# A change to a kernel

A Trainium2 kernel in raw Bass. Each change is traced through the code before it is run; then its result is given, and at the end why.

## The inputs

The reference program's inputs, by name, type and shape:

~~~text
x: float32 [2, 1024, 256]
ctx_1024: float32 [2, 77, 256]
L0_xattn_ln1_w: float32 [256]
L0_xattn_ln1_b: float32 [256]
L0_xattn_ln2_w: float32 [256]
L0_xattn_ln2_b: float32 [256]
L0_xattn_Wq: float32 [256, 1024]
L0_xattn_Wkv: float32 [256, 2048]
L0_xattn_Wo: float32 [1024, 256]
L0_ffn_Wr: float32 [8, 256]
L0_ffn_br: float32 [8]
L0_ffn_W1: float32 [8, 1024, 256]
L0_ffn_b1: float32 [8, 1024]
L0_ffn_W2: float32 [8, 256, 1024]
L0_ffn_b2: float32 [8, 256]
L0_ffn_gamma: float32 [256]
L0_ffn_beta: float32 [256]
L1_xattn_Wq: float32 [256, 256]
L1_xattn_bq: float32 [256]
L1_xattn_Wk: float32 [256, 256]
L1_xattn_bk: float32 [256]
L1_xattn_Wv: float32 [256, 256]
L1_xattn_bv: float32 [256]
L1_xattn_Wo: float32 [256, 256]
L1_xattn_bo: float32 [256]
L1_ffn_Wr: float32 [256, 8]
L1_ffn_router_bias: float32 [8]
L1_ffn_Wg: float32 [4, 256, 128]
L1_ffn_Wu: float32 [4, 256, 128]
L1_ffn_Wd: float32 [4, 128, 256]
L1_ffn_conv_w: float32 [4, 1, 256]
L1_ffn_conv_b: float32 [256]
~~~

## The kernel

This version passes the check below. Parts that the changes do not touch are left out, as marked.

~~~python
from contextlib import ExitStack
import concourse.bass as bass
from concourse import mybir
P = 128
ALU = mybir.AluOpType
ACT = mybir.ActivationFunctionType
AX = mybir.AxisListType
F32 = mybir.dt.float32
F32R = mybir.dt.float32r
U32 = mybir.dt.uint32
BF16 = mybir.dt.bfloat16
F16 = mybir.dt.float16
RMAX = bass.bass_isa.ReduceOp.max
B, T, D = 2, 1024, 256
S = 77
SP = S + 1
NC = D // P
NT = B * T // P
TB = T // P
HD = 64
PAIRS = 1024 // P
KT = TB + 1
NK = T + SP
NKP = NK + 2
HALF = 512
# ... lines 26 to 28 left out
AHEAD = 3
# ... lines 30 to 33 left out
E0, F0 = 8, 1024
FC = F0 // P
GR = B * T // HALF
E1, EM = 8, 4
# ... lines 38 to 43 stand in the diff
            watt, bqk1, bvo1, wgu, wd, convw, convb, out):
    stack = ExitStack()
    with stack:
        def sb(name, shape, dt=F32):
            return stack.enter_context(nc.sbuf_tensor(name, shape, dt))
        def sem(name):
            return stack.enter_context(nc.semaphore(name))
        ps = stack.enter_context(nc.psum_tensor("ps", [P, 8, HALF], F32))
# ... lines 52 to 55 left out
        pv_bank = ps[:, 7, 0:4 * (HD + 1)].rearrange("p (q d) -> p q d", q=4)
        X = sb("X", [P, NT, D])
        with ExitStack() as early:
            Y = early.enter_context(nc.sbuf_tensor("Y", [P, NT, D], F32))
        wv = {k: sb("wv_" + k, [P, NC, KT * P - P], F32R) for k in "hl"}
        ident = sb("ident", [P, P])
# ... lines 62 to 64 left out
        zeros = sb("zeros", [P, 1])
        st0 = ExitStack()
        def sb0(name, shape, dt=F32):
            return st0.enter_context(nc.sbuf_tensor(name, shape, dt))
        C = sb0("C", [P, B, D])
# ... lines 70 to 76 left out
        Q = {k: sb0("Q_" + k, [P, T], F32R) for k in "hl"}
        K = {k: sb0("K_" + k, [P, NKP], F32R) for k in "hl"}
# ... lines 79 to 85 left out
        AT = sb0("AT", [P, TB, P])
        with ExitStack() as early:
            wv_raw = early.enter_context(nc.sbuf_tensor("wv_raw", [P, NC, KT * P - P], F32))
        ATT = {k: sb0("ATT_" + k, [P, T], F32R) for k in "hl"}
        bounds = sb0("bounds", [P, 2])
        bound = sb0("bound", [P, 2])
        vs = sb0("vs", [P, 4])
        rsum = sb0("rsum", [P, 4])
# ... lines 94 to 97 left out
        XT = {k: sb("XT_" + k, [P, NC, B, PAD + T], F32R) for k in "hl"}
# ... lines 99 to 102 left out
        logits = sb("logits", [P, NT, E0])
        top = sb("top", [P, NT, 8])
        topi = sb("topi", [P, NT, 8], U32)
        topf = sb("topf", [P, NT, 2])
# ... lines 107 to 119 stand in the diff
        w2s = {k: sb1("w2_" + k, [P, 2, FC, D], F32R) for k in "hl"}
        hf = sb1("hf", [P, 2, HALF])
        hs = {k: sb1("h_" + k, [P, 4, HALF], F32R) for k in "hl"}
        st1.close()
        st2 = ExitStack()
        def sb2(name, shape, dt=F32):
            return st2.enter_context(nc.sbuf_tensor(name, shape, dt))
        C1 = sb2("C1", [P, B, D])
        CT = {k: sb2("CT_" + k, [P, NC, B, SP], F32R) for k in "hl"}
        wa_raw = sb2("wa_raw", [P, 4, NC, D])
        wa = {k: sb2("wa_" + k, [P, 4, NC, D], F32R) for k in "hl"}
        bqk = sb2("bqk", [P, 2, NC])
        bvo_raw = sb2("bvo_raw", [1, 2, D])
        bvo = {k: sb2("bvo_" + k, [1, 2, D], F32R) for k in "hl"}
        ones_row = sb2("ones_row", [1, P], F32R)
# ... lines 135 to 150 stand in the diff
        st3 = ExitStack()
        def sb3(name, shape, dt=F32):
            return st3.enter_context(nc.sbuf_tensor(name, shape, dt))
# ... lines 154 to 169 left out
        s_const = sem("constants_ready")
# ... lines 171 to 196 left out
        s_rec = sem("sums_inverted")
        s_norm = sem("attention_normalised")
        s_out = sem("output_written")
        s_in1 = sem("expert_inputs_loaded")
        s_xn = sem("tokens_normalised")
# ... lines 202 to 215 left out
        s_hf = sem("hidden_bank_free")
        s_hlo = sem("hidden_lo_ready")
        s_down = sem("hidden_used")
# ... lines 219 to 237 stand in the diff
        s_conv = sem("convolution_bank_full")
        s_convfree = sem("convolution_bank_free")
        s_gu = sem("gate_and_up_full")
# ... lines 241 to 247 left out
        s_ones = sem("layer1_constants_ready")
        def flat4(t):
            return t[:].rearrange("p a b c -> p (a b c)")
        def flat(t):
            return t[:] if len(t.shape) == 2 else t[:].rearrange(
                "p a b -> p (a b)" if len(t.shape) == 3 else "p a b c -> p (a b c)")
        chain = [0]
        def link(dve, ins):
            chain[0] += 1
            ins.then_inc(s_dve, 1)
            dve.wait_ge(s_dve, chain[0])
        lns = [0]
        def normalise(dve, src, dst, n, last=None):
# ... lines 261 to 282 left out
        def rstds(pool, k, n):
            pool.wait_ge(s_var, k)
            nc.gpsimd.tensor_tensor(ln_tmp[:, 4, 0:n], ln_tmp[:, 3, 0:n], nhalf[:, 0:n],
                                    ALU.pow).then_inc(s_rstd, 1)
# ... lines 287 to 299 left out
        def turns(eng, emit, batch=None, flush=None):
            for b in range(B):
# ... lines 302 to 306 left out
                if flush:
                    flush(b, jobs_before(b, PAIRS) if b + 1 < B else jobs_before(b, PAIRS - 1) + AWJOBS,
                          casts_before(b, PAIRS) if b + 1 < B else casts_before(b, PAIRS - 1) + 2)
        ATT0_JOBS = jobs_before(1, PAIRS - 1) + 2 * AWJOBS
        tbank = [ps[:, 6, :], ps[:, 7, :]]
        TJOBS = [(c, b, h) for b in range(B) for h in range(2) for c in range(NC)]
# ... lines 313 to 319 stand in the diff
        M1_AT, M1_MAX, M1_T = 1, 9, 10
        QK_AT, M0_AT, M0_MAX, M0_T = 14, 20, 28, 29
        WQK_AT, WO_SPLIT_AT = 4, 14
        UNITS = GR * FC
# ... lines 324 to 333 left out
        def _(sp):
            sp.wait_ge(s_zero, 1)
            sp.dma_start(C[0:S], ctx.rearrange("b s d -> s b d")).then_inc(s_in, 16)
# ... lines 337 to 381 left out
            for dst, src in ((wr_raw, wr), (rb, rbias.partition_broadcast(P)), (b2s, b2),
                             (gbs, gb.partition_broadcast(P))):
                sp.dma_start(dst[:], src).then_inc(s_in1, 16)
# ... lines 385 to 396 left out
            with sp.Fori(0, E0 // 2 - 1) as i:
                for k in range(2):
                    e = 2 * i + 2 + k
# ... lines 400 to 433 stand in the diff
            for g in range(GR):
                sp.wait_ge(s_acc1, 4 * EM * (g + 1))
                sp.dma_start(out[g // 2, HALF * (g % 2):HALF * (g % 2) + HALF].rearrange("(t p) d -> p t d", p=P),
                             X[:, 4 * g:4 * g + 4, :]).then_inc(s_out, 16)
            sp.wait_ge(s_out, 16 * GR)
        @block.gpsimd
        def _(pool):
            nc.gpsimd.memset(C[:], 0.0).then_inc(s_zero, 1)
            nc.gpsimd.memset(nhalf[:], -0.5).then_inc(s_const, 1)
            nc.gpsimd.memset(ident[:], 0.0).then_inc(s_const, 1)
            nc.gpsimd.memset(zeros[:], 0.0).then_inc(s_const, 1)
            nc.gpsimd.memset(V["h"][:, :, :, HD:HD + 1], 1.0).then_inc(s_const, 1)
            nc.gpsimd.memset(V["l"][:, :, :, HD:HD + 1], 0.0).then_inc(s_const, 1)
            pool.wait_ge(s_const, 7)
            nc.gpsimd.affine_select(out=ident[:], in_=ident[:], compare_op=ALU.not_equal, fill=1.0, base=0,
                                    pattern=[[-1, P]], channel_multiplier=1).then_inc(s_const, 1)
# ... lines 450 to 491 left out
            def split_part(raw, hi, lo, done, n):
                nc.gpsimd.tensor_tensor(hi, raw, zeros[:, 0:1].to_broadcast([P, raw.shape[1]]), ALU.add).then_inc(done, 1)
                pool.wait_ge(done, 2 * n + 1)
                nc.gpsimd.tensor_tensor(lo, raw, hi.bitcast(F32), ALU.subtract).then_inc(done, 1)
# ... lines 496 to 505 left out
            def expert(e, k, i, more):
                for u in range(UNITS):
                    n = UNITS * e + u
                    pool.wait_ge(s_hf, n + 1 + 2)
                    nc.gpsimd.tensor_tensor(hs["l"][:, u % 4], hf[:, u % 2], hs["h"][:, u % 4].bitcast(F32),
                                            ALU.subtract).then_inc(s_hlo, 1)
                    if more and u in SPLIT_AFTER:
                        next_chunk(e, 1 - k, SPLIT_AFTER[u])
            def next_chunk(e, place, j):
# ... lines 515 to 517 left out
                    pool.wait_ge(s_down, UNITS * e + 4)
                if f == 0:
# ... lines 520 to 552 stand in the diff
            split_part(wgu_raw[:].rearrange("p e a c n -> p (e a c n)"),
                       wgus["h"][:].rearrange("p e a c n -> p (e a c n)"),
                       wgus["l"][:].rearrange("p e a c n -> p (e a c n)"), s_w3, 0)
            split_part(flat(wd_raw), flat(wds["h"]), flat(wds["l"]), s_w3, 1)
            for n in range(GR * EM):
                pool.wait_ge(s_ghi, n + 1)
                nc.gpsimd.tensor_tensor(gs["l"][:, n % 3], gated[:, n % 2], gs["h"][:, n % 3].bitcast(F32),
                                        ALU.subtract).then_inc(s_glo, 1)
        @block.scalar
        def _(act):
            act.wait_ge(s_in, 16 * 7)
            for k, (b, c, h) in enumerate(LATJOBS):
# ... lines 565 to 567 left out
                nc.scalar.activation(lat["h"][:, b, c, HALF * h:HALF * h + n], shared[k % 2][:, 0:n], ACT.Identity,
                                     bias=lnp[:, w + 1, c:c + 1], scale=lnp[:, w, c:c + 1]).then_inc(s_lat_hi, 1)
            def round_qk(j, job, bk):
                act.wait_ge(s_job, job + 1)
                dst = (Q["h"][:, 0:HALF], Q["h"][:, HALF:T], K["h"][:, 0:HALF], K["h"][:, HALF:T], K["h"][:, T:NK])[j]
# ... lines 573 to 609 left out
            def flush(b, job, cast):
                for j in range(2):
                    act.wait_ge(s_job, job + j + 1)
                    nc.scalar.copy(ATT["h"][:, HALF * j:HALF * j + HALF], shared[(job + j) % 2]).then_inc(s_cast, 1)
            turns(act, turn, next_batch, flush)
            def transposed_hi(z):
                for k, (c, b, h) in enumerate(TJOBS):
                    act.wait_ge(s_tj, (0, 20, 28)[z] + k + 1)
                    nc.scalar.copy(XT["h"][:, c, b, PAD + HALF * h:PAD + HALF * h + HALF], tbank[k % 2]).then_inc(s_thi, 1)
            transposed_hi(0)
            act.wait_ge(s_rexp_in, 1)
            nc.scalar.activation(rw[:, 1, :], rw[:, 0, :], ACT.Exp).then_inc(s_rexp, 1)
            act.wait_ge(s_in1, 16 * 4)
            def expert(e, k, i, more):
                act.wait_ge(s_b1e[k], 16 * i + 16)
                for u in range(UNITS):
                    n = UNITS * e + u
                    act.wait_ge(s_up, n + 1)
                    act.wait_ge(s_down, n + 1)
# ... lines 629 to 642 stand in the diff
                                 scale=-1.0).then_inc(s_rexp, 1)
            for n in range(GR * EM):
# ... lines 645 to 651 left out
                nc.scalar.copy(gs["h"][:, n % 3], gated[:, n % 2]).then_inc(s_ghi, 1)
        @block.vector
        def _(dve):
# ... lines 655 to 664 left out
            nc.vector.tensor_reduce(bounds[:, 0:1], lnp[:].rearrange("p a c -> p (a c)"), AX.X, ALU.max,
                                    apply_absolute_value=True)
# ... lines 667 to 712 left out
            def values(b, job, cast):
                for j in range(VJOBS):
                    kt, half = divmod(j, 2)
# ... lines 716 to 718 left out
                    nc.vector.scalar_tensor_tensor(out=V["l"][0:m, kt, heads, 0:HD],
                                                   in0=shared[(job + j) % 2][0:m].rearrange("p (h d) -> p h d", d=HD),
                                                   scalar=vs[0:m, 0:1], in1=V["h"][0:m, kt, heads, 0:HD],
                                                   op0=ALU.mult, op1=ALU.subtract).then_inc(s_jobfree, 1)
# ... lines 723 to 728 left out
            max_join(TB)
            max_rows(0, 0)
# ... lines 731 to 742 stand in the diff
                                        ATT["h"][:, HALF * j:HALF * j + HALF].bitcast(F32), ALU.subtract) \
                    .then_inc(s_jobfree, 1)
            def add_out(b, job, j, bk, more=0):
                dve.wait_ge(s_job, job + 2 + j + 1)
                xt = X[:, TB * b + 2 * j:TB * b + 2 * j + 2, :]
# ... lines 748 to 861 left out
            def add_group(e, g):
                dve.wait_ge(s_down, UNITS * e + FC * (g + 1) + 4)
                for t in range(4):
                    yt = Y[:, 4 * g + t, :]
                    ins = nc.vector.scalar_tensor_tensor(out=yt, in0=acc_banks[g % 2][:, t * D:t * D + D],
                                                         scalar=R[:, 4 * g + t, bass.ds(e, 1)], in1=yt,
                                                         op0=ALU.mult, op1=ALU.add)
                ins.then_inc(s_accfree, 1)
# ... lines 870 to 872 left out
            dve.wait_ge(s_accfree, GR * E0 + 2)
            normalise(dve, Y, Y, NT)
            link(dve, nc.vector.tensor_tensor(Y[:], Y[:], gbs[:, 0:1, :].to_broadcast([P, NT, D]), ALU.mult))
            link(dve, nc.vector.tensor_tensor(Y[:], Y[:], gbs[:, 1:2, :].to_broadcast([P, NT, D]), ALU.add))
# ... lines 877 to 948 stand in the diff
            dve.wait_ge(s_in3, 16 * 4)
            link(dve, nc.vector.tensor_copy(cwh[:], cw[:, 0, :]))
            link(dve, nc.vector.tensor_tensor(cw[:, 1, :], cw[:, 0, :], cwh[:].bitcast(F32), ALU.subtract))
            for k in range(TAPS * NC):
                for i, u in enumerate("hl"):
                    src = cwh[:, k:k + 1].bitcast(F32) if u == "h" else cw[:, 1, k:k + 1]
                    ins = nc.vector.tensor_scalar(diag[u][:, k, :], ident[:], src, None, ALU.mult)
            ins.then_inc(s_w3d, 1)
# ... lines 957 to 1009 left out
        def _(pe):
# ... lines 1011 to 1023 left out
            def product(o, pairs, **kw):
                n = len(pairs)
                for k, (l, r) in enumerate(pairs):
                    mm = nc.tensor.matmul(o, l, r, start=(k == 0), stop=(k == n - 1), **kw)
                return mm
# ... lines 1029 to 1179 left out
            def group(u, c, g):
                return XT[u][:, c, g // 2, PAD + HALF * (g % 2):PAD + HALF * (g % 2) + HALF]
# ... lines 1182 to 1210 left out
            def down(e, k, u):
# ... lines 1212 to 1217 left out
                for t in range(4):
                    o = acc_banks[g % 2][:, t * D:t * D + D]
                    for j, (a, b) in enumerate(RANDL):
                        mm = nc.tensor.matmul(o, hs[a][:, u % 4, t * P:t * P + P], w2s[b][:, k, f, :],
                                              start=(f == 0 and j == 0 and t % 2 == 0), stop=(f == FC - 1 and j == 2),
                                              skip_group_check=True)
                mm.then_inc(s_down, 1)
# ... lines 1225 to 1230 left out
                    down(e, k, u)
            for u in range(UP_AHEAD):
                up(0, 0, u)
# ... lines 1234 to 1327 stand in the diff
                                     [(A1T[u][:, c, q], wa[v][:, 3, c, :]) for c in range(NC) for u, v in RANDL]
                                     + [(ones_row[:], bvo[u][:, 1, :]) for u in "hl"])
                    mm.then_inc(s_a1, 1)
            transposes(2)
            route(2, 1)
            def gate_up(n):
# ... lines 1334 to 1336 left out
                for a, bk in enumerate((gate_banks[n % 2], up_banks[n % 2])):
                    product(bk, [(wgus[u][:, e, a, c, :], group(v, c, g))
                                 for c in range(NC) for u, v in RANDL]).then_inc(s_gu, 1)
            def down1(n):
                g, e = divmod(n, EM)
                pe.wait_ge(s_glo, n + 1)
                for t in range(4):
                    if n >= 1 and t % 2 == 0:
                        pe.wait_ge(s_acc1, 4 * (n - 1) + t + 2)
                    mm = product(down_banks[t // 2][:, t % 2 * D:t % 2 * D + D],
# ... lines 1347 to 1415 left out
~~~

## The check

Each version is built for the chip and then run in the instruction-level simulator with its race detector on. The run must end, and the outputs must be finite and agree with the reference within bounds. A version can fail by a data race, a semaphore race, a deadlock, NaN or inf, wrong values, a read of memory that it has not written, or a refusal by the build. The simulator fills memory that was never written with NaN and refuses most reads of bytes that still belong to an earlier tile.

## Change 1, to the kernel above

~~~diff
--- before.py
+++ after.py
@@ -38,6 +38,9 @@
 TAPS = 4
 PAD = 4
 H1, D1 = 16, 16
+HC = P // D1
+K1S = 2 * H1 * B
+RING1 = 4
 XJ = 2 * GR
 RANDL = (("h", "h"), ("h", "l"), ("l", "h"))
 def program(nc, x, ctx, ln1w, ln1b, ln2w, ln2b, wqk0, wv0, wo0, wr, rbias, w1, b1, w2, b2, gb,
@@ -107,13 +110,13 @@
         rw = sb("rw", [P, 4, NT])
         oh = sb("oh", [P, 2, NT, E0])
         R = sb("R", [P, NT, E0])
+        gbs = sb("gbs", [P, 2, D])
         st1 = ExitStack()
         def sb1(name, shape, dt=F32):
             return st1.enter_context(nc.sbuf_tensor(name, shape, dt))
         RT = sb1("RT", [E0, NT, P])
         b2s = sb1("b2s", [E0, D])
         b1e = sb1("b1e", [P, 2, FC])
-        gbs = sb1("gbs", [P, 2, D])
         w1_raw = sb1("w1_raw", [P, FC, NC * P])
         w2_raw = sb1("w2_raw", [P, FC, D])
         w1s = {k: sb1("w1_" + k, [P, 2, FC, NC * P], F32R) for k in "hl"}
@@ -135,16 +138,20 @@
         ident_r = sb2("ident_r", [P, P], F32R)
         mask_f = sb2("mask_f", [P, 2, P])
         mask = sb2("mask", [P, 2, P], F32R)
-        kf = sb2("kf", [P, NC, B * SP])
+        mask4 = sb2("mask4", [P, HC // 2, SP], F32R)
+        hmask = sb2("hmask", [P, HC])
+        sel = sb2("sel", [H1, H1, SP], F32R)
         K1 = {k: sb2("K1_" + k, [P, NC, B * SP], F32R) for k in "hl"}
-        V1 = sb2("V1", [P, B, H1, D1 + 1])
-        qf = sb2("qf", [P, HALF])
-        Q1 = {k: sb2("Q1_" + k, [P, NC, T], F32R) for k in "hl"}
-        QS = sb2("QS", [P, 4, T], F32R)
-        KS = sb2("KS", [P, 4, SP], F32R)
-        PT1 = sb2("PT1", [P, 3, HALF])
-        m8 = sb2("m8", [P, 2, TB])
-        m8T = sb2("m8T", [TB, 2, P], F32R)
+        KD = {k: sb2("KD_" + k, [P, B, NC, HC, SP], F32R) for k in "hl"}
+        V1f = sb2("V1f", [P, B, H1, D1])
+        V1 = {k: sb2("V1_" + k, [P, B, H1, D1 + 1], F16) for k in "hl"}
+        vb = sb2("vb", [P, 2])
+        vs1 = sb2("vs1", [P, 3])
+        Q1 = {k: sb2("Q1_" + k, [P, NC, B, T], F32R) for k in "hl"}
+        m1 = sb2("m1", [P, B, TB, H1])
+        NM = sb2("NM", [H1, B, T], F32R)
+        PT1 = sb2("PT1", [P, RING1, HALF])
+        PR1 = sb2("PR1", [P, RING1, HALF], F16)
         rs8 = sb2("rs8", [P, TB])
         A1T = {k: sb2("A1T_" + k, [P, NC, HALF], F32R) for k in "hl"}
         st2.close()
@@ -219,19 +226,21 @@
         s_accfree = sem("output_banks_free")
         s_in2 = sem("layer1_attention_loaded")
         s_wa = sem("layer1_weights_split")
+        s_wah = sem("layer1_weights_rounded")
         s_a1 = sem("layer1_bank_full")
+        s_a1h = sem("layer1_bank_rounded")
         s_a1e = sem("layer1_bank_free")
-        s_q1f = sem("layer1_q_ready")
-        s_q1s = sem("layer1_q_split")
-        s_st1 = [sem(f"layer1_stack{i}_loaded") for i in range(4)]
+        s_kd = sem("layer1_key_blocks_hi")
+        s_kdl = sem("layer1_key_blocks_lo")
+        s_vb, s_vbr = sem("layer1_value_bounds"), sem("layer1_value_bound_ready")
+        s_v1 = sem("layer1_values_ready")
         s_mx1 = sem("layer1_max_banks_full")
         s_m8 = sem("layer1_max_ready")
-        s_m8t = sem("layer1_max_transposed")
-        s_m8T = sem("layer1_max_row_ready")
-        s_row1 = [sem(f"layer1_max_row{i}_loaded") for i in range(4)]
         s_sc1 = sem("layer1_scores_ready")
         s_ex1 = sem("layer1_exp_done")
+        s_r1p, s_r1v = sem("layer1_remainders_by_gpsimd"), sem("layer1_remainders_by_vector")
         s_pv1 = sem("layer1_pv_done")
+        s_rs1 = sem("layer1_sums_inverted")
         s_nm1 = sem("layer1_attention_normalised")
         s_in3 = sem("layer1_experts_loaded")
         s_w3 = sem("layer1_expert_weights_split")
@@ -313,7 +322,17 @@
         hidden_banks = [ps[:, 0, :], ps[:, 1, :]]
         acc_banks = [ps[:, 2:4, :].rearrange("p a n -> p (a n)"), ps[:, 4:6, :].rearrange("p a n -> p (a n)")]
         score1 = [ps[0:S, 3, :], ps[0:S, 4, :]]
-        pv1 = ps[:, 5, 0:TB * (D1 + 1)].rearrange("p (t d) -> p t d", t=TB)
+        pv1 = [ps[:, i, 0:TB * (D1 + 1)].rearrange("p (t d) -> p t d", t=TB) for i in (5, 2)]
+        CT_JOB, K_JOB, V_JOB, Q_JOB, NM_JOB, OUT_JOB = 0, 2, 4, 6, 14, 18
+        def max1_banks(i):
+            a = 3 * (i % 2) if i < TB * NC else 0
+            return ps[:, a:a + 2, 0:HC // 2 * SP]
+        WA_ORDER = (1, 2, 0, 3)
+        QJOBS = [(b, c, h) for b in range(B) for c in range(NC) for h in range(2)]
+        NM_AT = (18, 19)
+        CONST1 = 11
+        def upper1(k):
+            return PT1[:, k % RING1, :].bitcast(BF16).rearrange("p (n two) -> p n two", two=2)[:, :, 1]
         gate_banks, up_banks = [ps[:, 0, :], ps[:, 1, :]], [ps[:, 2, :], ps[:, 3, :]]
         down_banks = [ps[:, 4, :], ps[:, 5, :]]
         A_AT, WO_AT = 1, 3
@@ -400,34 +419,13 @@
                     load_expert(e)
                     sp.wait_ge(s_hf, UNITS * (e - 1) + 2)
                     sp.dma_start(b1e[:, k], b1[bass.ds(e, 1)].squeeze(0)).then_inc(s_b1e[k], 16)
-            sp.wait_ge(s_xn, 2)
+            sp.wait_ge(s_accfree, GR * E0 + 2)
             sp.wait_ge(s_zero, 2)
             sp.dma_start(C1[0:S], ctx.rearrange("b s d -> s b d")).then_inc(s_in2, 16)
             sp.dma_start(C1[S:SP], ctx[:, S - 1:S, :].rearrange("b s d -> s b d")).then_inc(s_in2, 16)
             sp.dma_start(wa_raw[:], watt).then_inc(s_in2, 16)
             sp.dma_start(bqk[:], bqk1).then_inc(s_in2, 16)
             sp.dma_start(bvo_raw[:], bvo1).then_inc(s_in2, 16)
-            def stack1(n):
-                b, h = divmod(n, H1)
-                r, c, k = slice(D1 * (h % 8), D1 * (h % 8) + D1), h // 8, slice(b * SP, b * SP + SP)
-                if n >= 4:
-                    sp.wait_ge(s_sc1, 2 * (n - 4) + 2)
-                for i, (q, kk) in enumerate((("h", "h"), ("l", "h"), ("h", "l"))):
-                    o = slice(D1 * i, D1 * i + D1)
-                    sp.dma_start(QS[o, n % 4, :].bitcast(F32), Q1[q][r, c, :].bitcast(F32)).then_inc(s_st1[n % 4], 16)
-                    sp.dma_start(KS[o, n % 4, :].bitcast(F32), K1[kk][r, c, k].bitcast(F32)).then_inc(s_st1[n % 4], 16)
-            def row1(n):
-                sp.wait_ge(s_m8T, n + 1)
-                sp.dma_start(QS[3 * D1:3 * D1 + 1, n % 4, :].bitcast(F32).rearrange("o (t p) -> o t p", t=TB),
-                             m8T[:, n % 2, :].bitcast(F32)).then_inc(s_row1[n % 4], 16)
-            for b in range(B):
-                sp.wait_ge(s_q1s, 8 * (b + 1))
-                for n in range(3):
-                    stack1(b * H1 + n)
-                for n in range(H1):
-                    if n + 3 < H1:
-                        stack1(b * H1 + n + 3)
-                    row1(b * H1 + n)
             sp.wait_ge(s_xn, 3)
             for dst, src in ((wgu_raw[:], wgu), (wd_raw[:], wd), (cw[:, 0, :], convw), (cb[:], convb)):
                 sp.dma_start(dst, src).then_inc(s_in3, 16)
@@ -520,33 +518,41 @@
                     pool.wait_ge(loaded, 16 * e + 32)
                 split_part(raw[:, f], parts["h"][:, place, f], parts["l"][:, place, f], done, FC * e + FC + f)
             experts(pool, expert)
-            rstds(pool, 5, NT)
-            rstds(pool, 6, NT)
-            pool.wait_ge(s_xn, 2)
+            pool.wait_ge(s_accfree, GR * E0 + 2)
             nc.gpsimd.memset(C1[:], 0.0).then_inc(s_zero, 1)
-            nc.gpsimd.memset(V1[:, :, :, D1:D1 + 1], 1.0).then_inc(s_const, 1)
+            nc.gpsimd.memset(V1["h"][:, :, :, D1:D1 + 1], 1.0).then_inc(s_const, 1)
+            nc.gpsimd.memset(V1["l"][:, :, :, D1:D1 + 1], 0.0).then_inc(s_const, 1)
             nc.gpsimd.memset(mask_f[:], 0.0).then_inc(s_const, 1)
-            pool.wait_ge(s_const, 13)
+            nc.gpsimd.memset(hmask[:], 1.0).then_inc(s_const, 1)
+            nc.gpsimd.memset(vb[:], 0.0).then_inc(s_const, 1)
+            pool.wait_ge(s_const, CONST1 + 5)
             nc.gpsimd.affine_select(out=mask_f[:, 0, :], in_=mask_f[:, 0, :], compare_op=ALU.is_ge, fill=-1e30, base=0,
                                     pattern=[[-1, P]], channel_multiplier=1).then_inc(s_const, 1)
             nc.gpsimd.affine_select(out=mask_f[:, 1, :], in_=mask_f[:, 1, :], compare_op=ALU.is_ge, fill=-1e30, base=0,
                                     pattern=[[1, P]], channel_multiplier=-1).then_inc(s_const, 1)
-            pool.wait_ge(s_in2, 16 * 5)
-            split_part(flat4(wa_raw), flat4(wa["h"]), flat4(wa["l"]), s_wa, 0)
-            for b in range(B):
-                for j in range(4):
-                    n = 4 * b + j
-                    c, h = divmod(j, 2)
-                    cols = slice(HALF * h, HALF * h + HALF)
-                    pool.wait_ge(s_q1f, n + 1)
-                    if j == 0 and b > 0:
-                        for stacked in s_st1:
-                            pool.wait_ge(stacked, 96 * H1 // 4 * b)
-                    nc.gpsimd.tensor_tensor(Q1["h"][:, c, cols], qf[:], zeros[:, 0:1].to_broadcast([P, HALF]),
-                                            ALU.add).then_inc(s_q1s, 1)
-                    pool.wait_ge(s_q1s, 2 * n + 1)
-                    nc.gpsimd.tensor_tensor(Q1["l"][:, c, cols], qf[:], Q1["h"][:, c, cols].bitcast(F32),
-                                            ALU.subtract).then_inc(s_q1s, 1)
+            nc.gpsimd.affine_select(out=hmask[:], in_=hmask[:], compare_op=ALU.is_ge, fill=0.0, base=0,
+                                    pattern=[[-D1, HC]], channel_multiplier=1).then_inc(s_const, 1)
+            pool.wait_ge(s_const, CONST1 + 8)
+            nc.gpsimd.affine_select(out=hmask[:], in_=hmask[:], compare_op=ALU.is_ge, fill=0.0, base=D1 - 1,
+                                    pattern=[[D1, HC]], channel_multiplier=-1).then_inc(s_const, 1)
+            rstds(pool, 5, NT)
+            rstds(pool, 6, NT)
+            for i, w in enumerate(WA_ORDER):
+                pool.wait_ge(s_wah, i + 1)
+                nc.gpsimd.tensor_tensor(flat(wa["l"][:, w]), flat(wa_raw[:, w]), flat(wa["h"][:, w]).bitcast(F32),
+                                        ALU.subtract).then_inc(s_wa, 1)
+            for c in range(NC):
+                pool.wait_ge(s_a1e, K_JOB + c + 1)
+                for b in range(B):
+                    keys = K1["l"][:, c, b * SP:b * SP + SP].bitcast(F32)
+                    nc.gpsimd.tensor_tensor(KD["l"][:, b, c], keys.unsqueeze(1).to_broadcast([P, HC, SP]),
+                                            hmask[:].unsqueeze(2).to_broadcast([P, HC, SP]), ALU.mult).then_inc(s_kdl, 1)
+            pool.wait_ge(s_vb, 1)
+            nc.gpsimd.partition_all_reduce(vb[:, 1:2], vb[:, 0:1], P, RMAX).then_inc(s_vbr, 1)
+            for k in range(0, K1S, 2):
+                pool.wait_ge(s_ex1, k + 1)
+                nc.gpsimd.tensor_tensor(PR1[0:S, k % RING1, :], PT1[0:S, k % RING1, :], upper1(k)[0:S],
+                                        ALU.subtract).then_inc(s_r1p, 1)
             rstds(pool, 7, NT)
             pool.wait_ge(s_xn, 3)
             pool.wait_ge(s_in3, 16 * 4)
@@ -629,14 +635,33 @@
                     nc.scalar.activation(hs["h"][:, u % 4], hidden_banks[u % 2], ACT.Relu,
                                          bias=b1e[:, k, u % FC:u % FC + 1]).then_inc(s_hhi, 1)
             experts(act, expert)
+            act.wait_ge(s_in2, 16 * 5)
+            for w in WA_ORDER:
+                nc.scalar.copy(wa["h"][:, w], wa_raw[:, w]).then_inc(s_wah, 1)
             transposed_hi(1)
-            for n in range(B * H1):
-                for a in range(2):
-                    k = 2 * n + a
-                    act.wait_ge(s_sc1, k + 1)
-                    if k >= 3:
-                        act.wait_ge(s_pv1, k - 2)
-                    nc.scalar.activation(PT1[0:S, k % 3, :], score1[k % 2], ACT.Exp, scale=D1 ** -0.5).then_inc(s_ex1, 1)
+            def round_job(j, dst, src, bias=None):
+                act.wait_ge(s_a1, j + 1)
+                ins = nc.scalar.copy(dst, src) if bias is None else \
+                    nc.scalar.activation(dst, src, ACT.Identity, bias=bias)
+                ins.then_inc(s_a1h, 1)
+            for c in range(NC):
+                j = CT_JOB + c
+                round_job(j, CT["h"][:, c], tbank[j % 2][:, 0:B * SP].rearrange("p (b s) -> p b s", b=B))
+            for c in range(NC):
+                j = K_JOB + c
+                round_job(j, K1["h"][:, c], tbank[j % 2][:, 0:B * SP], bqk[:, 1, c:c + 1])
+            for i, (b, c, h) in enumerate(QJOBS):
+                j = Q_JOB + i
+                round_job(j, Q1["h"][:, c, b, HALF * h:HALF * h + HALF], tbank[j % 2], bqk[:, 0, c:c + 1])
+            for k in range(K1S):
+                act.wait_ge(s_sc1, k + 1)
+                if k >= RING1:
+                    act.wait_ge(s_pv1, k - RING1 + 1)
+                nc.scalar.activation(PT1[0:S, k % RING1, :], score1[k % 2], ACT.Exp, scale=D1 ** -0.5).then_inc(s_ex1, 1)
+            for g in range(GR):
+                for c in range(NC):
+                    j = OUT_JOB + 4 * g + c
+                    round_job(j, A1T["h"][:, c, :], tbank[j % 2])
             transposed_hi(2)
             act.wait_ge(s_route, 2)
             nc.scalar.activation(logits[:], tbank[0][:, 0:NT * E1].rearrange("p (t e) -> p t e", t=NT), ACT.Exp,
@@ -731,12 +756,12 @@
             def unit_done(g, u):
                 dve.wait_ge(s_pv, STEPS * g + KT * (u + 1) + RING)
                 nc.vector.reciprocal(rsum[:], pv_bank[:, :, HD]).then_inc(s_rec, 1)
-                dve.wait_ge(s_rec, 8 * g + 2 * u + 1)
-                nc.vector.tensor_scalar(rsum[:], rsum[:], vs[:, 1:2], None, ALU.mult).then_inc(s_rec, 1)
-                dve.wait_ge(s_rec, 8 * g + 2 * u + 2)
+                dve.wait_ge(s_rec, 4 * g + u + 1)
                 h, half = u // 2, u % 2
-                nc.vector.tensor_tensor(AT[:, 4 * half:4 * half + 4, HD * h:HD * h + HD], pv_bank[:, :, 0:HD],
-                                        rsum[:].unsqueeze(2).to_broadcast([P, 4, HD]), ALU.mult).then_inc(s_norm, 1)
+                nc.vector.scalar_tensor_tensor(out=AT[:, 4 * half:4 * half + 4, HD * h:HD * h + HD],
+                                               in0=pv_bank[:, :, 0:HD], scalar=vs[:, 1:2],
+                                               in1=rsum[:].unsqueeze(2).to_broadcast([P, 4, HD]),
+                                               op0=ALU.mult, op1=ALU.mult).then_inc(s_norm, 1)
             def att_lo(cast, j, bk):
                 dve.wait_ge(s_cast, cast + j + 1)
                 nc.vector.tensor_tensor(ATT["l"][:, HALF * j:HALF * j + HALF], bk,
@@ -877,72 +902,104 @@
             link(dve, nc.vector.tensor_tensor(X[:], X[:], Y[:], ALU.add))
             normalise(dve, X, Y, NT, s_xn)
             transposed_lo(1)
-            nc.vector.memset(KS[32:64, :, :].bitcast(F32), 1.0).then_inc(s_ones, 1)
             nc.vector.memset(ones_row[:].bitcast(F32), 1.0).then_inc(s_ones, 1)
             nc.vector.tensor_copy(ident_r[:], ident[:]).then_inc(s_ones, 1)
-            dve.wait_ge(s_const, 15)
+            nc.vector.tensor_copy(sel[:], ident[0:H1, 0:H1].unsqueeze(2).to_broadcast([H1, H1, SP])).then_inc(s_ones, 1)
+            dve.wait_ge(s_const, CONST1 + 9)
             nc.vector.tensor_copy(mask[:], mask_f[:]).then_inc(s_ones, 1)
+            nc.vector.tensor_copy(mask4[:], mask_f[:, 0:1, 0:SP].to_broadcast([P, HC // 2, SP])).then_inc(s_ones, 1)
             dve.wait_ge(s_in2, 16 * 5)
             nc.vector.tensor_copy(bvo["h"][:], bvo_raw[:]).then_inc(s_ones, 1)
-            dve.wait_ge(s_ones, 5)
+            dve.wait_ge(s_ones, 6)
             nc.vector.tensor_tensor(bvo["l"][:], bvo_raw[:], bvo["h"][:].bitcast(F32), ALU.subtract).then_inc(s_ones, 1)
-            a1 = [0]
-            def job(n=1):
-                a1[0] += n
-                dve.wait_ge(s_a1, a1[0])
-                return tbank[(a1[0] - 1) % 2]
-            def split_bank(src, hi, lo):
-                link(dve, nc.vector.tensor_copy(hi, src))
-                nc.vector.tensor_tensor(lo, src, hi.bitcast(F32), ALU.subtract).then_inc(s_a1e, 1)
+            def rest_job(k, dst, src, hi, bias=None):
+                dve.wait_ge(s_a1h, k + 1)
+                ins = nc.vector.tensor_tensor(dst, src, hi.bitcast(F32), ALU.subtract) if bias is None else \
+                    nc.vector.scalar_tensor_tensor(out=dst, in0=src, scalar=bias, in1=hi.bitcast(F32),
+                                                   op0=ALU.add, op1=ALU.subtract)
+                ins.then_inc(s_a1e, 1)
             for c in range(NC):
-                bk = job()[:, 0:B * SP].rearrange("p (b s) -> p b s", b=B)
-                split_bank(bk, CT["h"][:, c], CT["l"][:, c])
+                rest_job(c, CT["l"][:, c], tbank[(CT_JOB + c) % 2][:, 0:B * SP].rearrange("p (b s) -> p b s", b=B),
+                         CT["h"][:, c])
             for c in range(NC):
-                bk = job()
-                link(dve, nc.vector.tensor_scalar(kf[:, c, :], bk[:, 0:B * SP], bqk[:, 1, c:c + 1], None, ALU.add))
-                split_bank(kf[:, c, :], K1["h"][:, c, :], K1["l"][:, c, :])
+                rest_job(2 + c, K1["l"][:, c], tbank[(K_JOB + c) % 2][:, 0:B * SP], K1["h"][:, c], bqk[:, 1, c:c + 1])
             for b in range(B):
-                bk = job()
-                nc.vector.tensor_copy(V1[0:S, b, :, 0:D1], bk[0:S, 0:D].rearrange("p (h d) -> p h d", h=H1)).then_inc(s_a1e, 1)
+                j = V_JOB + b
+                dve.wait_ge(s_a1, j + 1)
+                nc.vector.tensor_copy(V1f[0:S, b], tbank[j % 2][0:S, 0:D].rearrange("p (h d) -> p h d", h=H1)) \
+                    .then_inc(s_a1e, 1)
+            dve.wait_ge(s_a1e, V_JOB + B)
+            nc.vector.tensor_reduce(vb[0:S, 0:1], V1f[0:S].rearrange("p b h d -> p (b h d)"), AX.X, ALU.max,
+                                    apply_absolute_value=True).then_inc(s_vb, 1)
             for b in range(B):
-                for j in range(4):
-                    bk = job()
-                    n = 4 * b + j
-                    if n >= 1:
-                        dve.wait_ge(s_q1s, 2 * n)
-                    nc.vector.tensor_scalar(qf[:], bk, bqk[:, 0, j // 2:j // 2 + 1], None, ALU.add).then_inc(s_q1f, 1)
-                for n in range(b * H1, b * H1 + H1):
-                    def max1(n):
-                        dve.wait_ge(s_mx1, n + 1)
-                        for a in range(2):
-                            ins = nc.vector.reduce_max(m8[:, n % 2, 4 * a:4 * a + 4],
-                                                       ps[:, a, 0:4 * SP].rearrange("p (t s) -> p t s", t=4), AX.X)
-                        ins.then_inc(s_m8, 1)
-                        dve.wait_ge(s_m8t, n + 1)
-                        if n >= 2:
-                            dve.wait_ge(s_row1[(n - 2) % 4], 16 * ((n - 2) // 4 + 1))
-                        nc.vector.tensor_scalar(m8T[:, n % 2, :], ps[0:TB, 2, 0:P], -1.0, None, ALU.mult).then_inc(s_m8T, 1)
-                    def norm1(n):
-                        h = n % H1
-                        dve.wait_ge(s_pv1, 2 * n + 2)
-                        link(dve, nc.vector.reciprocal(rs8[:], pv1[:, :, D1]))
-                        nc.vector.tensor_tensor(Y[:, TB * b:TB * b + TB, D1 * h:D1 * h + D1], pv1[:, :, 0:D1],
-                                                rs8[:].unsqueeze(2).to_broadcast([P, TB, D1]), ALU.mult).then_inc(s_nm1, 1)
-                    if n == b * H1:
-                        max1(n)
-                        max1(n + 1)
-                    if n + 2 < b * H1 + H1:
-                        max1(n + 2)
-                    norm1(n)
+                for c in range(NC):
+                    keys = K1["h"][:, c, b * SP:b * SP + SP].bitcast(F32)
+                    nc.vector.tensor_tensor(KD["h"][:, b, c], keys.unsqueeze(1).to_broadcast([P, HC, SP]),
+                                            hmask[:].unsqueeze(2).to_broadcast([P, HC, SP]), ALU.mult).then_inc(s_kd, 1)
+            for i, (b, c, h) in enumerate(QJOBS):
+                cols = slice(HALF * h, HALF * h + HALF)
+                rest_job(4 + i, Q1["l"][:, c, b, cols], tbank[(Q_JOB + i) % 2], Q1["h"][:, c, b, cols],
+                         bqk[:, 0, c:c + 1])
+            def max1(i):
+                b, t, c = i // (TB * NC), i // NC % TB, i % NC
+                dve.wait_ge(s_mx1, i + 1)
+                nc.vector.reduce_max(m1[:, b, t, HC * c:HC * c + HC].rearrange("p (a h) -> p a h", a=2),
+                                     max1_banks(i).rearrange("p a (h s) -> p a h s", s=SP), AX.X).then_inc(s_m8, 1)
+            def max1_rows(b, half):
+                j = NM_JOB + 2 * b + half
+                dve.wait_ge(s_a1, j + 1)
+                nc.vector.tensor_scalar(NM[:, b, HALF * half:HALF * half + HALF], tbank[j % 2][0:H1], -1.0, None,
+                                        ALU.mult).then_inc(s_a1e, 1)
+            def norm1(n):
+                b, h = divmod(n, H1)
+                dve.wait_ge(s_pv1, 2 * n + 2)
+                nc.vector.reciprocal(rs8[:], pv1[n % 2][:, :, D1]).then_inc(s_rs1, 1)
+                dve.wait_ge(s_rs1, n + 1)
+                nc.vector.scalar_tensor_tensor(out=Y[:, TB * b:TB * b + TB, D1 * h:D1 * h + D1],
+                                               in0=pv1[n % 2][:, :, 0:D1], scalar=vs1[:, 1:2],
+                                               in1=rs8[:].unsqueeze(2).to_broadcast([P, TB, D1]),
+                                               op0=ALU.mult, op1=ALU.mult).then_inc(s_nm1, 1)
+            for i in range(TB * NC):
+                max1(i)
+            for half in range(2):
+                max1_rows(0, half)
+            dve.wait_ge(s_vbr, 1)
+            link(dve, nc.vector.tensor_scalar(vs1[:, 2:3], vb[:, 1:2], 1e-30, None, ALU.max))
+            link(dve, nc.vector.tensor_scalar(vs1[:, 2:3].bitcast(U32), vs1[:, 2:3].bitcast(U32), 0x7F800000, None,
+                                              ALU.bitwise_and))
+            link(dve, nc.vector.reciprocal(vs1[:, 0:1], vs1[:, 2:3]))
+            link(dve, nc.vector.tensor_scalar(vs1[:, 0:1], vs1[:, 0:1], 16384.0, None, ALU.mult))
+            nc.vector.tensor_scalar(vs1[:, 1:2], vs1[:, 2:3], 1.0 / 16384.0, None, ALU.mult)
+            for b in range(B):
+                ins = nc.vector.tensor_scalar(V1["h"][0:S, b, :, 0:D1], V1f[0:S, b], vs1[0:S, 0:1], None, ALU.mult)
+            link(dve, ins)
+            for b in range(B):
+                nc.vector.scalar_tensor_tensor(out=V1["l"][0:S, b, :, 0:D1], in0=V1f[0:S, b], scalar=vs1[0:S, 0:1],
+                                               in1=V1["h"][0:S, b, :, 0:D1], op0=ALU.mult, op1=ALU.subtract) \
+                    .then_inc(s_v1, 1)
+            for k in range(K1S):
+                if k % 2 == 0 and k > 0:
+                    norm1(k // 2 - 1)
+                r = k + AHEAD - 1
+                if r % 2 == 1 and r < K1S:
+                    dve.wait_ge(s_ex1, r + 1)
+                    nc.vector.tensor_tensor(PR1[0:S, r % RING1, :], PT1[0:S, r % RING1, :], upper1(r)[0:S],
+                                            ALU.subtract).then_inc(s_r1v, 1)
+                if k < TB * NC:
+                    max1(TB * NC + k)
+                if k in NM_AT:
+                    max1_rows(1, k - NM_AT[0])
+            norm1(K1S // 2 - 1)
             for g in range(GR):
                 for c in range(NC):
-                    bk = job()
-                    split_bank(bk, A1T["h"][:, c, :], A1T["l"][:, c, :])
-                for j in range(2):
-                    bk = job()
-                    xt = X[:, 4 * g + 2 * j:4 * g + 2 * j + 2, :]
-                    nc.vector.tensor_tensor(xt, xt, bk.rearrange("p (t d) -> p t d", t=2), ALU.add).then_inc(s_a1e, 1)
-            dve.wait_ge(s_a1e, a1[0] - 8)
+                    rest_job(12 + NC * g + c, A1T["l"][:, c, :], tbank[(OUT_JOB + 4 * g + c) % 2], A1T["h"][:, c, :])
+                for i in range(2):
+                    j = OUT_JOB + 4 * g + 2 + i
+                    dve.wait_ge(s_a1, j + 1)
+                    xt = X[:, 4 * g + 2 * i:4 * g + 2 * i + 2, :]
+                    nc.vector.tensor_tensor(xt, xt, tbank[j % 2].rearrange("p (t d) -> p t d", t=2), ALU.add) \
+                        .then_inc(s_a1e, 1)
+            dve.wait_ge(s_a1e, OUT_JOB + 4 * GR)
             normalise(dve, X, Y, NT, s_xn)
             transposed_lo(2)
             link(dve, nc.vector.memset(ones_f[:], 1.0))
@@ -1234,94 +1291,114 @@
             experts(pe, expert)
             transposes(1)
             pe.wait_ge(s_tfree, 16)
-            pe.wait_ge(s_ones, 6)
+            pe.wait_ge(s_ones, 7)
             pe.wait_ge(s_in2, 16 * 5)
-            a1 = [0]
-            def job():
-                a1[0] += 1
-                if a1[0] > 2:
-                    need = a1[0] - 2
-                    if need <= 6:
-                        pe.wait_ge(s_a1e, need)
-                    elif need <= 14:
-                        pe.wait_ge(s_q1f, need - 6)
-                    else:
-                        pe.wait_ge(s_a1e, need - 8)
-                return tbank[(a1[0] - 1) % 2]
+            def job(j):
+                if j >= 2:
+                    pe.wait_ge(s_a1e, j - 1)
+                return tbank[j % 2]
             for c in range(NC):
-                bk = job()
+                bk = job(CT_JOB + c)
                 for b in range(B):
                     mm = nc.tensor.transpose(bk[:, b * SP:b * SP + SP], C1[0:SP, b, c * P:c * P + P], ident[0:SP, 0:SP])
                 mm.then_inc(s_a1, 1)
-            pe.wait_ge(s_a1e, NC)
+            pe.wait_ge(s_a1e, K_JOB)
+            pe.wait_ge(s_wa, 1)
+            for ic in range(NC):
+                product(job(K_JOB + ic)[:, 0:B * SP],
+                        [(wa[u][:, 1, c, ic * P:ic * P + P], CT[v][:, c].rearrange("p b s -> p (b s)"))
+                         for c in range(NC) for u, v in RANDL]).then_inc(s_a1, 1)
             pe.wait_ge(s_wa, 2)
-            for ic in range(NC):
-                product(job()[:, 0:B * SP], [(wa[u][:, 1, c, ic * P:ic * P + P], CT[v][:, c].rearrange("p b s -> p (b s)"))
-                                             for c in range(NC) for u, v in RANDL]).then_inc(s_a1, 1)
             for b in range(B):
-                product(job()[0:S, 0:D], [(CT[u][:, c, b, 0:S], wa[v][:, 2, c, :]) for c in range(NC) for u, v in RANDL]
+                product(job(V_JOB + b)[0:S, 0:D],
+                        [(CT[u][:, c, b, 0:S], wa[v][:, 2, c, :]) for c in range(NC) for u, v in RANDL]
                         + [(ones_row[:, 0:S], bvo[u][:, 0, :]) for u in "hl"]).then_inc(s_a1, 1)
-            def max1(n):
-                pe.wait_ge(s_st1[n % 4], 96 * (n // 4 + 1))
-                if n >= 1:
-                    pe.wait_ge(s_m8, n)
-                for t in range(TB):
-                    o = ps[:, t // 4, t % 4 * SP:t % 4 * SP + SP]
-                    mm = nc.tensor.matmul(o, QS[0:3 * D1, n % 4, t * P:t * P + P], KS[0:3 * D1, n % 4, :],
-                                          start=True, stop=(t > 0))
+            pe.wait_ge(s_wa, 3)
+            for i, (b, ic, h) in enumerate(QJOBS):
+                product(job(Q_JOB + i), [(wa[u][:, 0, c, ic * P:ic * P + P], group(v, c, 2 * b + h))
+                                         for c in range(NC) for u, v in RANDL]).then_inc(s_a1, 1)
+            def max1(i):
+                b, t, c = i // (TB * NC), i // NC % TB, i % NC
+                if i < TB * NC and i >= 2:
+                    pe.wait_ge(s_m8, i - 1)
+                elif i >= TB * NC:
+                    pe.wait_ge(s_m8, i)
+                q = Q1["h"][:, c, b, t * P:t * P + P]
+                for a in range(2):
+                    o = max1_banks(i)[:, a]
+                    keys = KD["h"][:, b, c, HC // 2 * a:HC // 2 * a + HC // 2].rearrange("p h s -> p (h s)")
+                    mm = nc.tensor.matmul(o, q, keys, start=True, stop=(t > 0))
                     if t == 0:
-                        mm = nc.tensor.matmul(o, ident_r[:], mask[:, 0, 0:SP], start=False, stop=True)
+                        mm = nc.tensor.matmul(o, ident_r[:], mask4[:].rearrange("p h s -> p (h s)"), start=False, stop=True)
                 mm.then_inc(s_mx1, 1)
-                pe.wait_ge(s_m8, n + 1)
-                if n >= 1:
-                    pe.wait_ge(s_m8T, n)
-                nc.tensor.transpose(ps[0:TB, 2, 0:P], m8[:, n % 2, :], ident[:]).then_inc(s_m8t, 1)
-            def scores1(n):
-                pe.wait_ge(s_row1[n % 4], 16 * (n // 4 + 1))
-                for a in range(2):
-                    k = 2 * n + a
-                    if k >= 2:
-                        pe.wait_ge(s_ex1, k - 1)
-                    mm = nc.tensor.matmul(score1[k % 2], KS[0:3 * D1 + 1, n % 4, 0:S],
-                                          QS[0:3 * D1 + 1, n % 4, HALF * a:HALF * a + HALF], start=True, stop=(a == 1))
-                    if a == 0:
-                        mm = nc.tensor.matmul(score1[k % 2][:, 0:P], ident_r[0:S, 0:S], mask[0:S, 1, :],
-                                              start=False, stop=True)
-                    mm.then_inc(s_sc1, 1)
-            def attend1(n):
+            def max1_rows(b, half):
+                bk = job(NM_JOB + 2 * b + half)
+                for t in range(4):
+                    mm = nc.tensor.transpose(bk[0:H1, t * P:t * P + P], m1[:, b, 4 * half + t, :], ident[:])
+                mm.then_inc(s_a1, 1)
+            def scores1(k):
+                n, a = divmod(k, 2)
                 b, h = divmod(n, H1)
-                for a in range(2):
-                    k = 2 * n + a
-                    pe.wait_ge(s_ex1, k + 1)
-                    if a == 0 and n >= 1:
-                        pe.wait_ge(s_nm1, n)
-                    for t in range(4):
-                        mm = nc.tensor.matmul(pv1[:, 4 * a + t, :], PT1[0:S, k % 3, t * P:t * P + P], V1[0:S, b, h, :],
-                                              start=True, stop=True)
-                    mm.then_inc(s_pv1, 1)
-            for b in range(B):
-                for j in range(4):
-                    ic, h = divmod(j, 2)
-                    product(job(), [(wa[u][:, 0, c, ic * P:ic * P + P], group(v, c, 2 * b + h))
-                                    for c in range(NC) for u, v in RANDL]).then_inc(s_a1, 1)
-                last = b * H1 + H1
-                max1(b * H1)
-                max1(b * H1 + 1)
-                for n in range(b * H1, last):
-                    scores1(n)
-                    if n + 2 < last:
-                        max1(n + 2)
-                    attend1(n)
+                c = h // HC
+                if k >= 2:
+                    pe.wait_ge(s_ex1, k - 1)
+                o = score1[k % 2]
+                q = slice(HALF * a, HALF * a + HALF)
+                ops = [(KD[u][:, b, c, h % HC, 0:S], Q1[v][:, c, b, q]) for u, v in RANDL]
+                ops.append((sel[:, h, 0:S], NM[:, b, q]))
+                for i, (l, r) in enumerate(ops):
+                    mm = nc.tensor.matmul(o, l, r, start=(i == 0), stop=(i == 3 and a == 1))
+                if a == 0:
+                    mm = nc.tensor.matmul(o[:, 0:P], ident_r[0:S, 0:S], mask[0:S, 1, :], start=False, stop=True)
+                mm.then_inc(s_sc1, 1)
+            def attend1(k):
+                n, a = divmod(k, 2)
+                b, h = divmod(n, H1)
+                if a == 0 and n >= 2:
+                    pe.wait_ge(s_nm1, n - 1)
+                if k % 2 == 0:
+                    pe.wait_ge(s_r1p, k // 2 + 1)
+                else:
+                    pe.wait_ge(s_r1v, k // 2 + 1)
+                for t in range(4):
+                    c = slice(t * P, t * P + P)
+                    mm = product(pv1[n % 2][:, 4 * a + t, :],
+                                 [(p[0:S, c], V1[v][0:S, b, h, :]) for p in (upper1(k), PR1[:, k % RING1, :]) for v in "hl"])
+                mm.then_inc(s_pv1, 1)
+            pe.wait_ge(s_a1e, Q_JOB + 4)
+            pe.wait_ge(s_kd, B * NC)
+            for i in range(TB * NC):
+                max1(i)
+            pe.wait_ge(s_m8, TB * NC)
+            for half in range(2):
+                max1_rows(0, half)
+            pe.wait_ge(s_a1e, NM_JOB + 2)
+            pe.wait_ge(s_kdl, B * NC)
+            for k in range(AHEAD):
+                scores1(k)
+            pe.wait_ge(s_v1, B)
+            for k in range(K1S):
+                if k + AHEAD == K1S // 2:
+                    pe.wait_ge(s_a1e, NM_JOB + 4)
+                if k + AHEAD < K1S:
+                    scores1(k + AHEAD)
+                if k < TB * NC:
+                    max1(TB * NC + k)
+                attend1(k)
+                if k in NM_AT:
+                    pe.wait_ge(s_m8, 2 * TB * NC)
+                    max1_rows(1, k - NM_AT[0])
             pe.wait_ge(s_nm1, B * H1)
+            pe.wait_ge(s_wa, 4)
             for g in range(GR):
                 for c in range(NC):
-                    bk = job()
+                    bk = job(OUT_JOB + 4 * g + c)
                     for t in range(4):
                         mm = nc.tensor.transpose(bk[:, t * P:t * P + P], Y[:, 4 * g + t, c * P:c * P + P], ident[:])
                     mm.then_inc(s_a1, 1)
-                pe.wait_ge(s_a1e, 6 + 4 * g + 2)
+                pe.wait_ge(s_a1e, OUT_JOB + 4 * g + 2)
                 for j in range(2):
-                    bk = job()
+                    bk = job(OUT_JOB + 4 * g + 2 + j)
                     for t in range(2):
                         q = slice((2 * j + t) * P, (2 * j + t) * P + P)
                         mm = product(bk[:, t * D:t * D + D],
~~~

### Trace

1. The diff, hunk by hunk.
 - Constants: `HC`=8, `K1S`=64, `RING1`=4.
 - `gbs` moves from the st1 scope to persistent memory.
 - st2: new `mask4`, `hmask`, `sel`, `KD`, `V1f`, F16 `V1`, `vb`, `vs1`, `Q1` by batch, `m1`, `NM`, `PT1` ring of 4, F16 `PR1`; the stacked buffers go.
 - Semaphores: `s_wah`, `s_a1h`, `s_kd`, `s_kdl`, `s_vb`, `s_vbr`, `s_v1`, `s_r1p`, `s_r1v`, `s_rs1` arrive; the stack and row semaphores go.
 - Banks: `pv1` in 5 and 2, maxima in 0-1 or 3-4, scores 3-4, jobs 6-7.
 - SP: layer-1 loads wait on `s_accfree`; stack and row DMAs go.
 - Pool: masks, weight remainders, `KD["l"]`, the all-reduce, even remainders.
 - ACT: rounds weights and job banks, then 64 exps.
 - DVE: `unit_done` fused in layer 0; the layer-1 body is rewritten with odd remainders.
 - PE: jobs by number, masked-key scores, attention in four products.

2. Space. Visible persistent bytes per partition, `gbs` included: X 16384, Y/wv 16384, XT 32896, and small ones 6020, together 71684. st2 totals 133828, led by Q1 32768, KD 19968, wa 16384, then wa_raw, NM, PT1 and A1T at 8192 each. The sum is 205512 against about 212992 usable; 7480 remain for the unprinted small tensors. No overflow can be shown.

3. Early reuse of st1. Pool and SP now wait `s_accfree >= GR*E0+2` instead of `s_xn >= 2`, so `gbs` would be overwritten while DVE still reads it, had it stayed in st1; its move answers that. Each `s_accfree` increment follows `s_down`, hence the last PE reads of `w2s` and `hs`. The reuse is ordered for the printed accesses.

4. Constant counts. From 11, five memsets give 16 (`CONST1 + 5`), three selects 19 (`CONST1 + 8`), the last 20 (`CONST1 + 9`), which DVE awaits. `hmask` keeps 16j <= p <= 16j+15. Pool reads it for `KD["l"]` after `s_a1e >= 3`, which DVE increments after that wait of 20. `s_ones` gets seven increments: ones_row, ident_r, sel, mask, mask4, and two for bvo; DVE waits 6, PE 7. Closed.

5. Job banks. `s_a1` and `s_a1e` follow jobs CT 0-1, K 2-3, V 4-5, Q 6-13, NM 14-17, OUT 18-33; the final wait is 18+16=34. `job(j)` waits `j - 1`, which frees the bank used by job j-2. `s_a1h` counts 2+2+8+8, matching DVE indices `c`, `2 + c`, `4 + i`, `12 + NC * g + c`. `WA_ORDER` (1,2,0,3) matches waits 1 to 4. A1T for group g+1 is written after an `s_a1` that follows group g's products. Closed.

6. Maxima. For i<16 banks alternate 0-1 and 3-4 with `s_m8 >= i - 1`; for i>=16 banks 0-1 with `s_m8 >= i`. Scores take banks 3-4 only after `s_m8 >= 16`. Head 8c+4a+h agrees between `m1` and `KD`. One VectorE read spans two banks, which the Trainium skill's advanced-details page allows. `NM` of batch 1 is made at k=18 and 19 and needed from `scores1(32)`, issued at k=29 behind `s_a1e >= 18`. Closed.

7. Exp ring. `exp(k)` waits `s_pv1 >= k - 3` for k>=4, so `PT1` slot k%4 has been read by `attend1(k-4)`. At PE step k, `scores1(k+3)` needs exp k+1, which needs attend k-3, already issued. Exps 0 to 3 need no `s_pv1`. `pv1[n % 2]` is guarded by `s_nm1 >= n - 1`. No cycle appears here.

8. Remainders: who writes each `PR1` slot before `attend1` reads it? Pool runs `for k in range(0, K1S, 2)`: 0, 2, ..., 62, 32 increments of `s_r1p`; even waits `k // 2 + 1` reach 32. DVE takes the odd ones with `r = k + AHEAD - 1` and AHEAD = 3, so r = k+2. At k=0, r=2, rejected by `r % 2 == 1`. At k=1, r=3, first accepted. At k=61, r=63; at k=63, r=65, rejected by `r < K1S`. The set is 3, 5, ..., 63, which is 31 values. Is r=1 made elsewhere? The printed DVE lines before the loop hold maxima, `max1_rows`, the value scale and V1, with no `PR1`; the Pool loop never takes 1. No printed line writes slot 1 before r=5, and `PR1` is a new name.

9. Consequence at k=1. `attend1(1)` executes `pe.wait_ge(s_r1v, 1)`. DVE's r=3 needs `s_ex1 >= 4`; `scores1(3)` is issued at PE step 0 and exp 3 has no ring wait, so this increment arrives. The wait is therefore met by the remainder for slot 3, and PE reads `PR1[0:77, 1, c]`, whose bytes nothing in this tensor has written. Could r=5 fill slot 1 in time? It needs exp 5, which waits `s_pv1 >= 2`, so `attend1(1)` must already have finished. The unwritten read occurs on every schedule.

10. What those bytes hold. `PR1` begins about 121508 bytes into st2, past st1's roughly 111700, so they are either never written, hence NaN, or an older tensor's data. The unprinted st0 lines would decide which. Both cases are invalid reads.

11. Consequence at the end. `attend1(63)` waits `s_r1v >= 32`, but only 31 increments exist, so PE would stop there, with `norm1(31)` behind it. Waits between, such as `attend1(3)` at `s_r1v >= 2`, are met by r=5, and slot 3 then holds its own remainder. The hang is certain if the run gets that far, yet comes long after step 9.

12. Remaining places. `unit_done` now increments `s_rec` once per unit and waits `4 * g + u + 1`, consistent if four units form a group as the old factor 8 implies. The V1 scale masks the exponent bits of the global maximum from the all-reduce, after `s_vbr`. Neither comes earlier as a fault.

13. Forecast. The missing remainder for k=1 is the defect. The first effect met is PE reading `PR1` slot 1 without a write, certain on every schedule; the short count that hangs `attend1(63)` is also certain but later. The read of unwritten or stale memory should be reported first, with a hang or NaN as the alternative forms of the same fault.

Verdict before the run: it reads memory that it has not written, or goes out of bounds (chance of passing: 3 in 100).

### Result

The version read memory that it had not written, or went out of bounds.

~~~text
RuntimeError: Attempt to read data for sbuf tensor PR1 (id: 112) accessed memory that's potentially conflicting with
  - ATT_h (line 71, 
~~~

## Trying a fix

Steps 8 to 10 found this fault: the refused `PR1` read is `attend1(1)` on slot 1, whose odd remainder 1 is never made. `ATT_h`, the older tensor named with line 71 before the message is cut off, answers step 10: stale bytes.

~~~diff
--- before.py
+++ after.py
@@ -981,5 +981,5 @@
                 if k % 2 == 0 and k > 0:
                     norm1(k // 2 - 1)
-                r = k + AHEAD - 1
+                r = k + AHEAD - 2
                 if r % 2 == 1 and r < K1S:
                     dve.wait_ge(s_ex1, r + 1)
~~~

With `AHEAD` = 3, even k from 0 to 62 now give r = 1 to 63: 32 increments, enough for `attend1(63)`. At k = 0 the vector engine waits for exp 1, scored before the PE loop; later, `norm1(k // 2 - 1)` needs only remainder k - 1, made at k - 2. No cycle or extra space follows. The remaining risk is a later fault, in values or left-out lines, that this read hid. Chance of passing: 86 in 100.

The patched version passed the check.

The pass bears out the cause: with remainder 1 made at k=0, the read is accepted and the run ends; the patched version was not run on a chip. The patch cures the fault but gives up one trip of lead, since remainder r now comes at trip r-1, not r-2. Making remainder 1 before the loop would keep it. The sentence above that `norm1(k // 2 - 1)` "needs only remainder k - 1" is false: it waits for `s_pv1 >= k`, and `attend1(k-2)` also needs gpsimd's remainder k-2.

## Why change 1 failed

A ring slot must be written before it is read: that rule comes from the check, and the missing index from the code. Before the change `attend1` read `PT1` itself, after `s_ex1` had counted that very exp, so no separate remainder could be missing. A chip would be harmed too (not run): the product would take leftover bytes as the F16 remainder, and the last odd wait would never be met.

The trace in hindsight. Step 8 decided it by running `r` by hand from the first trip, and step 9 showed that the read is met on every schedule. The result settles the doubt left in step 10: the bytes belong to an older tensor, rather than to memory never written. The second effect, step 11's short count, is absent from the patched version, which makes 32 increments; the hang itself was not run. Step 12 rests on left-out lines for four units in a group.

To carry over. When a producer of ring slots runs ahead of its loop, list the indices it makes from the first trip and count its increments against the last wait; here the offset skipped index 1, and a count wait was met by a later slot's write.
